# A change to a kernel

A Trainium2 kernel in raw Bass. Each change is traced through the code before it is run; then its result is given, and at the end why.

## The inputs

From the reference program:

~~~python
kernel_name = 'mk_perceiver_d1_seqx_r8_c9bd00'
~~~

The reference program's inputs, by name, type and shape:

~~~text
x: float32 [16, 32, 512]
ctx_4096: float32 [16, 512, 512]
L0_xattn_Wq: float32 [512, 512]
L0_xattn_Wk: float32 [512, 128]
L0_xattn_Wv: float32 [512, 128]
L0_xattn_Wo: float32 [512, 512]
L0_attn_Wq: float32 [512, 512]
L0_attn_Wk: float32 [512, 128]
L0_attn_Wv: float32 [512, 128]
L0_attn_Wo: float32 [512, 512]
L0_ffn_weight_q3: int8 [8192, 12]
L0_ffn_weight_norm: float32 [8192, 1]
L0_ffn_bias: float32 [512]
~~~

## The kernel

This version passes the check below. Parts that the changes do not touch are left out, as marked.

~~~python
from contextlib import ExitStack
import numpy as np
import concourse.bass as bass
from concourse import mybir
from concourse.alu_op_type import AluOpType as ALU
F32 = mybir.dt.float32
F32R = mybir.dt.float32r
BF16 = mybir.dt.bfloat16
I32 = mybir.dt.int32
U8 = mybir.dt.uint8
ACT = mybir.ActivationFunctionType
AX = mybir.AxisListType.X
P = 128
B, S, D, KEYS = 16, 32, 512, 512
HEADS, G, HD = 32, 8, 16
R = HEADS // G
KV = G * HD
C = D // P
KT = KEYS // P
TOK = B * S
TILES = TOK // P
BPT = P // S
GS = 32
SCALE = float(HD) ** -0.5
EPS = 1e-5
MASKED = -1e30
NGRP = D * TILES // GS
NTRIP = NGRP * GS // 8
CHUNKED = ("residual1", "queries", "keys_values")
STEPS = [(step, c) for step in ("residual1", "normalise1", "transpose1", "queries", "keys_values", "heads_to_columns",
                                "spread_values", "scores", "probabilities", "transpose_probabilities", "attend",
# ... lines 32 to 49 left out
STACK = SLOTS * HD
HALF = G // 2
MROWS = 3 * HALF
ROWS = STACK + MROWS
VW = HD + 1
TILE = 32
def constants():
    inv = (1.0 / np.float32(10000.0) ** (np.arange(0, HD, 2, dtype=np.float32)[: HD // 2] / np.float32(HD))).astype(np.float32)
    ang = np.arange(S, dtype=np.float32)[:, None] * inv[None, :]
    cos, sin = np.cos(ang).astype(np.float32), np.sin(ang).astype(np.float32)
    rope = np.stack([np.concatenate([cos, cos], 1), np.concatenate([-sin, sin], 1)], 1)
    rope = np.tile(rope, (P // S, 1, 1)).astype(np.float32)
    t = np.arange(P) % S
# ... lines 63 to 77 stand in the diff
        def sb(name, shape, dt=F32):
            return ctx.enter_context(nc.sbuf_tensor(name, shape, dt))
        def sem(name):
            return ctx.enter_context(nc.semaphore(name))
        ident = sb("ident_sb", [P, P])
        ident_h = sb("ident_h", [P, P], BF16)
# ... lines 84 to 90 stand in the diff
        wkv_l = sb("wkv_l", [P, 2, C, KV], F32R)
        swq_h, swq_l, wT_h, wT_l = (sb(name, [P, C, D], F32R) for name in ("swq_h", "swq_l", "wT_h", "wT_l"))
        cx = sb("cx", [P, 2, KT, D])
        cT_h = sb("cT_h", [P, C, KEYS], F32R)
        cT_l = sb("cT_l", [P, C, KEYS], F32R)
        kparts = sb("kparts", [P, 2, 3, KEYS], BF16)
        kres = sb("kres", [P, KEYS])
        vT = sb("vT", [P, KEYS])
        vaug = sb("vaug", [P, 4, KT, G, VW])
        kstack = sb("kstack", [P, 4, G, KEYS], BF16)
        qstack = sb("qstack", [P, G, 4, P], BF16)
        zeros = sb("zeros", [P, KEYS], BF16)
        negmax = sb("negmax", [P, 2, G])
        maxres = sb("maxres", [P, 2, HALF])
        mwide = sb("mwide", [P, 2, P], BF16)
        mparts = mwide[:, :, STACK:ROWS].rearrange("p h (k j) -> p h k j", k=3)
        rden = sb("rden", [P, 2, G])
        o_raw = sb("o_raw", [P, 2, P])
        o_sb = sb("o_sb", [P, 2, G, HD])
        oT = sb("oT", [P, TILES, R, P])
        xs = sb("xs", [P, TILES, D])
        st = sb("st", [P, TILES, 6])
        mv = sb("mv", [P, TILES, 2])
        rstd = sb("rstd", [P, TILES])
        q3 = sb("q3_sb", [P, TILES, D // GS * 3], I32)
        wnorm = sb("wnorm", [P, 2, NGRP])
        region = sb("region", [P, 11264])
# ... lines 118 to 128 left out
        xh = xh.rearrange("p (t n) -> p t n", t=TILES)
        qparts = qparts.bitcast(BF16).rearrange("p (k b r t) -> p k b r t", k=3, b=B, r=R)
# ... lines 131 to 133 left out
        by_tile = lambda words: words.rearrange("p (t n) -> p t n", t=TILES)
# ... lines 135 to 137 left out
        v2 = by_tile(region[:, 10752:11264])
        old_cx = cx[:].rearrange("p i a d -> p (i a d)")
        old_raw = wkv_raw[:].rearrange("p i c n -> p (i c n)")
        old_kstack = kstack[:].rearrange("p i g n -> p (i g n)").bitcast(F32)
        xnT_h, xnT_l = cT_h, cT_l
        wo = old_cx[:, 0:2048].rearrange("p (r n) -> p r n", r=R)
        swq = old_cx[:, 2048:4096].rearrange("p (c n) -> p c n", c=C)
        q_rot = by_tile(old_cx[:, 2048:4096])
        o2T = q_rot.rearrange("p t (r b n) -> p t r b n", r=R, b=BPT)
        rotk_b = by_tile(old_raw[:, 0:512])
        k2T = by_tile(old_raw[:, 512:1024])
        kbd = by_tile(region[:, 0:4096]).rearrange("p t (b g k) -> p t b g k", b=BPT, g=G)
        p2 = by_tile(old_kstack[:, 0:4096]).rearrange("p t (b g k) -> p t b g k", b=BPT, g=G)
# ... lines 151 to 157 stand in the diff
        qbytes = scratch[:, 0:3 * NTRIP].bitcast(I32).rearrange("p (n k) -> p n k", k=3)
        qvals = scratch[:, 3 * NTRIP:11 * NTRIP].bitcast(I32).rearrange("p (n k) -> p n k", k=8)
        wq_dg = qstack[:].rearrange("p g i n -> p (g i n)").bitcast(F32).rearrange("p (c r n) -> p c r n", c=C, r=R)
        bits = scratch[:, 11 * NTRIP:15 * NTRIP].bitcast(I32).rearrange("p (k n) -> p k n", k=4)
        def bank(name):
            return ctx.enter_context(nc.psum_tensor(name, [P, 512], F32))
        b_t = bank("b_t")
        b_x = bank("b_x")
        b_k = bank("b_k")
        b_v = bank("b_v")
        b_s = bank("b_s")
        b_c = [bank(f"b_c{i}") for i in range(2)]
        b_d = bank("b_d")
        b_y = (b_x, b_s)
        b_tx = (b_t, b_x)
        o_rows = b_d[:, 2 * P:4 * P]
        o_cols = b_d[:, 2 * P:3 * P]
        m_rows = b_d[:, 3 * P:3 * P + P // 2].bitcast(BF16)
        b_first = (b_t, b_x, b_s, b_c[0])
        bank_x, bank_y = (b_k, b_t, b_c[0], b_x), (b_v, b_s, b_c[1], b_d)
        names = """first_half wk_loaded wv_loaded consts_loaded ident_loaded x_loaded xwq_loaded sel_loaded packed_loaded
            wk_high wv_high wk_split wv_split first_queries identh_ready ones_ready ctx_transposed ctx_high ctx_low k_summed v_chunk k_high k_res
            k_mid k_low vT_ready v_transposed v_ready s_ready max_ready mpart_high mpart_res mpart_mid mpart_ready
            m_transposed mrows_ready st_ready exp_ready pv_ready oraw_ready oraw_transposed rden_ready o_ready o_transposed oT_ready
# ... lines 182 to 189 stand in the diff
        (first_half, wk_loaded, wv_loaded, consts_loaded, ident_loaded, x_loaded, xwq_loaded, sel_loaded, packed_loaded,
         wk_high, wv_high, wk_split, wv_split, first_queries, identh_ready, ones_ready, ctx_transposed, ctx_high, ctx_low, k_summed, v_chunk, k_high, k_res,
         k_mid, k_low, vT_ready, v_transposed, v_ready, s_ready, max_ready, mpart_high, mpart_res, mpart_mid, mpart_ready,
         m_transposed, mrows_ready, st_ready, exp_ready, pv_ready, oraw_ready, oraw_transposed, rden_ready, o_ready, o_transposed, oT_ready,
# ... lines 194 to 201 stand in the diff
            [sem(f"{name}{i + 1}") for i in range(2)] for name in ("ln_stats", "ln_aggr", "ln_var", "ln_std", "ln_rstd", "xn_ready"))
        ctx_loaded = [sem(f"ctx_loaded{i}") for i in range(2)]
        kstack_loaded = [sem(f"kstack_loaded{i}") for i in range(4)]
        qstack_loaded = [sem(f"qstack_loaded{i}") for i in range(4)]
        LAST, TRIPS = B + 1, 3
        def slots(eng, slot, start, trips=TRIPS):
            for n in range(start):
                slot(n, 0)
            with eng.Fori(0, trips) as trip:
                for n in range(start, start + 4):
                    slot(n, trip)
            for n in range(start + 4 * trips, LAST + 1):
                slot(n, 0)
        def looped(trip):
            return not isinstance(trip, int)
        def live(m, trip):
            return looped(trip) or 0 <= m < B
        def wait(eng, semaphore, per, m, extra, trip):
# ... lines 220 to 232 left out
        def splits_keys(n, g, trip):
            return g == 1 and (looped(trip) or 1 <= n < B - 1)
# ... lines 235 to 241 left out
        def weight_chunk(n, g):
            if n == B - 2 and g in (2, 4, 6):
                return g // 2 - 1
            return C - 1 if (n, g) == (B - 1, 0) else None
# ... lines 246 to 264 left out
        def _(sp):
            def load_ctx(m, trip):
                sp.dma_start(cx[:, m % 2], ctx_d[4 * trip + m].rearrange("(p a) d -> p a d", a=KT)).then_inc(ctx_loaded[m % 2], 16)
            def stack_keys(m, part):
                for s in range(SLOTS):
                    if K_PART[s] == part:
                        sp.dma_start(kstack[HD * s:HD * s + HD, m % 4], kparts[:, m % 2, part]).then_inc(kstack_loaded[m % 4], 16)
            def stack_queries(m, trip):
                for s in range(SLOTS):
                    sp.dma_start(qstack[HD * s:HD * s + HD, :, m % 4],
                                 qparts[:, Q_PART[s], 4 * trip + m].rearrange("p r t -> p (r t)")).then_inc(qstack_loaded[m % 4], 16)
            def opening():
                first, half = ctx_d[0].rearrange("(p a) d -> p a d", a=KT), D // 2
                sp.dma_start(cx[:, 0, :, 0:half], first[:, :, 0:half]).then_inc(first_half, 16)
                sp.dma_start(wkv_raw[:, 0], xwk_d.rearrange("(c p) m -> p c m", p=P)).then_inc(wk_loaded, 16)
                sp.dma_start(cx[:, 0, :, half:D], first[:, :, half:D]).then_inc(ctx_loaded[0], 16)
                sp.dma_start(wkv_raw[:, 1], xwv_d.rearrange("(c p) m -> p c m", p=P)).then_inc(wv_loaded, 16)
                sp.dma_start(xs[:], xf).then_inc(x_loaded, 16)
                sp.dma_start(xwq, xwq_d.rearrange("(c p) n -> p c n", p=P)).then_inc(xwq_loaded, 16)
                load_ctx(1, 0)
                sp.wait_ge(ctx_transposed, C)
                load_ctx(2, 0)
                sp.dma_start(q3[:], q3_d.rearrange("(t p g) k -> p t (g k)", t=TILES, p=P)).then_inc(packed_loaded, 16)
                sp.dma_start(wnorm[:, 0].rearrange("p (t g) -> p t g", t=TILES),
                             norm_d.rearrange("(t p g) a -> p t (g a)", t=TILES, p=P)).then_inc(packed_loaded, 16)
                for part, done in enumerate((k_high, k_mid, k_low)):
                    sp.wait_ge(done, 1)
                    stack_keys(0, part)
                for part, done in enumerate((q_high, q_mid, q_low)):
                    sp.wait_ge(done, R)
                    for s in range(SLOTS):
                        if Q_PART[s] == part:
                            sp.dma_start(qstack[HD * s:HD * s + HD].rearrange("p g b n -> p g (b n)"),
                                         qparts[:, part, 0:4].rearrange("p b r t -> p (b r t)")).then_inc(first_queries, 16)
            def slot(n, trip):
# ... lines 300 to 302 left out
                if looped(trip):
                    passed, transposed, split = (
                        sp.snap(step * trip + base) for step, base in
# ... lines 306 to 308 left out
                if live(n + 3, trip):
                    sp.wait_ge(ctx_transposed, transposed)
                    load_ctx(n + 3, trip)
                if live(m, trip):
                    if not looped(trip) and m == 2:
                        sp.wait_ge(unpacked, 1)
                        for i in (2, 3):
                            sp.dma_start(kstack[STACK:ROWS, i].bitcast(I32), sel_d).then_inc(sel_loaded, 16)
                        sp.wait_ge(sel_loaded, 64)
                    for part, done in enumerate((k_high, k_mid, k_low)):
                        sp.wait_ge(done, split)
                        stack_keys(m, part)
                if live(n + 2, trip) and (looped(trip) or n >= 2):
                    sp.wait_ge(st_ready, passed)
# ... lines 323 to 329 stand in the diff
                    for i, w in enumerate((swk_d, swv_d)):
                        sp.dma_start(swkv[:, i], w.rearrange("(c p) n -> p c n", p=P)).then_inc(swkv_loaded, 16)
                    sp.wait_ge(ctx_transposed, C * (B - 1))
                    for g in range(G):
                        sp.dma_start(wo[HD * g:HD * g + HD],
                                     xwo_d[R * HD * g:R * HD * (g + 1)].rearrange("(r d) n -> d r n", r=R)).then_inc(weights_loaded, 16)
                if n == B - 2:
                    sp.wait_ge(ctx_transposed, C * B)
                    sp.dma_start(swq, swq_d.rearrange("(c p) n -> p c n", p=P)).then_inc(swq_loaded, 16)
                    sp.wait_ge(qstack_loaded[(B - 1) % 4], 16 * SLOTS * (B // 4 - 1))
                    for g in range(G):
                        sp.dma_start(swo[HD * g:HD * g + HD],
# ... lines 342 to 347 stand in the diff
            sp.wait_ge(out_stored, 16 * TILES)
        @block.gpsimd
        def _(pool):
            nc.gpsimd.memset(vaug[:, :, :, :, HD:VW], 1.0).then_inc(ones_ready, 1)
            nc.gpsimd.memset(mwide[:], 0.0).then_inc(mwide_ready, 1)
            nc.gpsimd.memset(zeros[:], 0.0).then_inc(zeros_ready, 1)
            pool.wait_ge(mwide_ready, 1)
            pool.wait_ge(zeros_ready, 1)
            def key_parts(m, trip):
                wait(pool, k_res, 1, m, 1, trip)
                wait_ring(pool, kstack_loaded, m - 2, trip, SLOTS)
                nc.gpsimd.tensor_tensor(kparts[:, m % 2, 1], kres[:], zeros[:], ALU.add).then_inc(k_mid, 1)
                wait(pool, k_mid, 1, m, 1, trip)
                nc.gpsimd.tensor_tensor(kparts[:, m % 2, 2], kres[:], kparts[:, m % 2, 1], ALU.subtract).then_inc(k_low, 1)
            def max_parts(m, half, trip):
                nm = negmax[:, m % 2, HALF * half:HALF * half + HALF]
                wait(pool, max_ready, G, m, HALF * (half + 1), trip)
                wait(pool, m_transposed, 2, m - 1, half + 1, trip)
                nc.gpsimd.tensor_tensor(mparts[:, half, 0], nm, zeros[:, 0:HALF], ALU.add).then_inc(mpart_high, 1)
# ... lines 367 to 369 left out
                nc.gpsimd.tensor_tensor(mparts[:, half, 1], maxres[:, half], zeros[:, 0:HALF], ALU.add).then_inc(mpart_mid, 1)
                wait(pool, mpart_mid, 2, m, half + 1, trip)
                nc.gpsimd.tensor_tensor(mparts[:, half, 2], maxres[:, half], mparts[:, half, 1], ALU.subtract).then_inc(mpart_ready, 1)
            def slot(n, trip):
# ... lines 374 to 378 left out
                    max_parts(n, 0, trip)
                if n == 1:
                    pool.wait_ge(unpacked, 1)
                    nc.gpsimd.tensor_tensor(wide, wide, wnorm[:, 1].unsqueeze(2).to_broadcast([P, NGRP, GS]), ALU.mult).then_inc(w_step, 1)
                if n == 2:
                    pool.wait_ge(w_step, 1)
                    nc.gpsimd.tensor_tensor(wide, wide, wnorm[:, 0].unsqueeze(2).to_broadcast([P, NGRP, GS]), ALU.subtract).then_inc(w_ready, 1)
                for g in range(G):
                    early(n, g, steps)
            def queries(t):
                pool.wait_ge(sq_turned, t + 1)
# ... lines 390 to 405 stand in the diff
            def transpose2(t):
                pool.wait_ge(xn_ready[1], t + 1)
                nc.gpsimd.tensor_tensor(xs[:, t], xs[:, t], bias[:], ALU.add).then_inc(x2b_ready, 1)
            nothing = lambda t: None
            steps = {step: nothing for step, _ in STEPS}
            steps.update(queries=queries, keys_values=keys_values, heads_to_columns=heads_to_columns,
                         probabilities=probabilities, transpose2=transpose2)
            wide = wnat.rearrange("p (n k) -> p n k", k=GS)
            def opening():
                pool.wait_ge(wv_high, 1)
                nc.gpsimd.tensor_tensor(wkv_l[:, 1], wkv_raw[:, 1], wkv_h[:, 1].bitcast(F32), ALU.subtract).then_inc(wv_split, 1)
# ... lines 417 to 424 left out
                nc.gpsimd.tensor_scalar(wnorm[:, 1], wnorm[:, 0], 2.0, None, ALU.mult).then_inc(w_scaled, 1)
# ... lines 426 to 431 left out
        def _(act):
            act.dma_start(ident[:], ident_d).then_inc(ident_loaded, 16)
            for i in range(2):
                act.dma_start(kstack[STACK:ROWS, i].bitcast(I32), sel_d).then_inc(sel_loaded, 16)
# ... lines 436 to 441 left out
            def max_rows(m, half, trip):
                wait(act, m_transposed, 2, m, half + 1, trip)
                if live(m - 1, trip):
                    wait(act, pv_ready, 2, m - 1, half + 1, trip)
                nc.scalar.activation(qstack[STACK:ROWS, HALF * half:HALF * half + HALF, m % 4],
                                     m_rows[STACK:ROWS].unsqueeze(1).to_broadcast([MROWS, HALF, P]),
                                     ACT.Copy).then_inc(mrows_ready, 1)
            def slot(n, trip):
                for g in range(G):
                    if splits_keys(n, g, trip):
                        key_high(n + 1, trip)
                    if g == 6 and live(n - 2, trip):
                        m = n - 2
                        wait(act, o_transposed, 1, m, 1, trip)
                        tile = m // BPT + trip
                        nc.scalar.activation(oT[:, tile, :, S * (m % BPT):S * (m % BPT) + S],
# ... lines 458 to 469 left out
                    if g == 2 and live(n - 2, trip):
                        m = n - 2
                        wait(act, pv_ready, 2, m, 2, trip)
# ... lines 473 to 481 left out
                    if live(n - 1, trip):
                        m = n - 1
                        wait(act, st_ready, G, m, g + 1, trip)
                        wait(act, pv_ready, 2, m - 1, g // HALF + 1, trip)
# ... lines 486 to 493 left out
            def transposed(t, norm):
                act.wait_ge((xn_transposed, xn2_transposed)[norm], t + 1)
                nc.scalar.activation(xnT_h[:, t], (bank_y, bank_x)[norm][t][:], ACT.Copy).then_inc((xnT_high, xnT2_high)[norm], 1)
            def split_weights(piece):
                if piece == 0:
                    act.wait_ge(v_chunk, C * B)
# ... lines 500 to 506 left out
            def heads_to_columns(t):
                act.wait_ge(q_transposed, t + 1)
                nc.scalar.activation(q2T[:, t].rearrange("p b (r t) -> p r b t", r=R),
                                     bank_x[t][:].rearrange("p (r b t) -> p r b t", r=R, b=BPT), ACT.Copy).then_inc(q2T_ready, 1)
                act.wait_ge(k_transposed, t + 1)
                nc.scalar.activation(k2T[:, t], bank_y[t][:, 0:P], ACT.Copy).then_inc(k2T_ready, 1)
            def scores(t):
                for half in range(2):
                    act.wait_ge(ss_shifted, 2 * t + half + 1)
                    pair = p2[:, t, 2 * half:2 * half + 2]
                    nc.scalar.activation(pair, pair, ACT.Exp, scale=SCALE).then_inc(p2_ready, 1)
            def transpose_probabilities(t):
                for half in range(2):
                    act.wait_ge(p_transposed, 2 * t + half + 1)
                    nc.scalar.activation(pT2[:, t, 2 * half:2 * half + 2], (bank_x, bank_y)[half][t][:].rearrange("p (b h n) -> p b h n", b=2, h=2),
                                         ACT.Copy).then_inc(pT2_ready, 1)
            def attend(t):
                act.wait_ge(so_summed, t + 1)
                nc.scalar.activation(o2T[:, t].rearrange("p r b t -> p b r t"),
                                     bank_x[t][:].rearrange("p (b r t) -> p b r t", b=BPT, r=R), ACT.Copy).then_inc(o2T_ready, 1)
            nothing = lambda t: None
            steps = {step: nothing for step, _ in STEPS}
            steps.update(residual1=lambda t: deviation(t, 0), transpose1=lambda t: transposed(t, 0), heads_to_columns=heads_to_columns,
                         scores=scores, transpose_probabilities=transpose_probabilities, attend=attend,
# ... lines 531 to 535 left out
            def query_high(r):
                act.wait_ge(q_summed, r + 1)
                nc.scalar.activation(qparts[:, 0, :, r], b_c[r % 2][:].rearrange("p (b t) -> p b t", t=S), ACT.Copy).then_inc(q_high, 1)
            def query_mid(r):
                act.wait_ge(q_res, r + 1)
                nc.scalar.activation(qparts[:, 1, :, r], xh[:, r].rearrange("p (b t) -> p b t", t=S), ACT.Copy).then_inc(q_mid, 1)
            def opening():
# ... lines 543 to 552 left out
                nc.scalar.activation(ident_h[:], ident[:], ACT.Copy).then_inc(identh_ready, 1)
# ... lines 554 to 561 left out
                for t in range(TILES):
# ... lines 563 to 581 left out
        def _(dve):
            nc.vector.memset(b_d[:], 0.0).then_inc(pv_zero, 1)
            def normalise(m, trip):
                acc = o_rows.rearrange("p (g v) -> p g v", v=TILE)
                wait(dve, oraw_transposed, 1, m, 1, trip)
                nc.vector.reciprocal(rden[:, m % 2], acc[:, :, HD]).then_inc(rden_ready, 1)
                wait(dve, rden_ready, 1, m, 1, trip)
                nc.vector.tensor_tensor(o_sb[:, m % 2], acc[:, :, 0:HD],
                                        rden[:, m % 2].unsqueeze(2).to_broadcast([P, G, HD]), ALU.mult).then_inc(o_ready, 1)
            def key_residue(m, trip):
                wait(dve, k_high, 1, m, 1, trip)
                wait(dve, k_low, 1, m - 1, 1, trip)
                nc.vector.tensor_tensor(kres[:], b_k[:], kparts[:, m % 2, 0], ALU.subtract).then_inc(k_res, 1)
            def copy_values(m, trip):
                wait(dve, v_transposed, 1, m, 1, trip)
                nc.vector.tensor_copy(vaug[:, m % 4, :, :, 0:HD],
                                      b_v[:].rearrange("p (a g d) -> p a g d", a=KT, g=G)).then_inc(v_ready, 1)
            def slot(n, trip):
                for g in range(G):
                    if live(n, trip):
                        wait(dve, s_ready, G, n, g + 1, trip)
                        if g % HALF == 0:
                            wait(dve, mpart_res, 2, n - 2, g // HALF + 1, trip)
# ... lines 605 to 624 left out
            def unpack(piece):
# ... lines 626 to 641 left out
                if piece == 5:
                    dve.wait_ge(unpack_step, 13)
                    nc.vector.tensor_scalar(wnat, qvals.rearrange("p n k -> p (n k)"), 1.0 / 7.0, None, ALU.mult).then_inc(unpacked, 1)
# ... lines 645 to 648 left out
            def query_residue(r):
                dve.wait_ge(q_high, r + 1)
                nc.vector.tensor_tensor(xh[:, r].rearrange("p (b t) -> p b t", t=S),
                                        b_c[r % 2][:].rearrange("p (b t) -> p b t", t=S),
                                        qparts[:, 0, :, r], ALU.subtract).then_inc(q_res, 1)
            def query_low(r):
                dve.wait_ge(q_mid, r + 1)
                nc.vector.tensor_tensor(qparts[:, 2, :, r], xh[:, r].rearrange("p (b t) -> p b t", t=S),
                                        qparts[:, 1, :, r], ALU.subtract).then_inc(q_low, 1)
            def opening():
# ... lines 659 to 665 left out
                for t in range(TILES):
                    nc.vector.bn_stats(st[:, t], xs[:, t]).then_inc(ln1_step, 1)
                for t in range(TILES):
                    dve.wait_ge(ln1_step, t + 1)
                    nc.vector.bn_aggr(mv[:, t], st[:, t]).then_inc(ln1_step, 1)
                dve.wait_ge(ln1_step, 2 * TILES)
# ... lines 672 to 675 left out
                dve.wait_ge(ln1_step, 2 * TILES + 1)
                for t in range(TILES):
                    nc.vector.tensor_scalar(xh[:, t], xs[:, t], mv[:, t, 0:1], rstd[:, t:t + 1], ALU.subtract, ALU.mult).then_inc(xh_ready, 1)
# ... lines 679 to 684 left out
                query_residue(0)
                context(1, 2)
                query_low(0)
                query_residue(1)
                context(1, 3)
                query_low(1)
                unpack(0)
                for r in (2, 3):
                    query_residue(r)
                    query_low(r)
                key_residue(1, 0)
# ... lines 696 to 702 stand in the diff
                nc.vector.bn_stats(st[:, t], xs[:, t]).then_inc(ln_stats[norm], 1)
                dve.wait_ge(ln_stats[norm], t + 1)
                nc.vector.bn_aggr(mv[:, t], st[:, t]).then_inc(ln_aggr[norm], 1)
                dve.wait_ge(ln_aggr[norm], t + 1)
                nc.vector.tensor_scalar(mv[:, t, 1:2], mv[:, t, 1:2], EPS, None, ALU.add).then_inc(ln_var[norm], 1)
            def normalise_rows(t, norm):
                dve.wait_ge(ln_std[norm], t + 1)
                if t == 0 and norm == 0:
                    dve.wait_ge(qstack_loaded[(B - 1) % 4], 16 * SLOTS * (B // 4 - 1))
                nc.vector.reciprocal(rstd[:, t:t + 1], rstd[:, t:t + 1]).then_inc(ln_rstd[norm], 1)
                dve.wait_ge(ln_rstd[norm], t + 1)
                nc.vector.tensor_scalar(xn[:, t], xs[:, t], mv[:, t, 0:1], rstd[:, t:t + 1], ALU.subtract, ALU.mult).then_inc(xn_ready[norm], 1)
            def transposed(t, norm):
                dve.wait_ge((xnT_high, xnT2_high)[norm], t + 1)
                nc.vector.tensor_tensor(xnT_l[:, t], (bank_y, bank_x)[norm][t][:], xnT_h[:, t].bitcast(F32),
# ... lines 718 to 726 left out
            def turn(src, a, b, shape, cs, sn, done):
                nc.vector.tensor_tensor(a, src, cs.to_broadcast(shape + [HD]), ALU.mult)
                nc.vector.tensor_tensor(b[..., 0:HD // 2], src[..., HD // 2:HD], sn[..., 0:HD // 2].to_broadcast(shape + [HD // 2]), ALU.mult)
                nc.vector.tensor_tensor(b[..., HD // 2:HD], src[..., 0:HD // 2], sn[..., HD // 2:HD].to_broadcast(shape + [HD // 2]), ALU.mult).then_inc(done, 1)
            cos = rope[:, 0].unsqueeze(1)
            sin = rope[:, 1].unsqueeze(1)
            def queries(t):
                dve.wait_ge(sq_summed, t + 1)
                count(dve, q_rot_ready, t - 1)
                a, b = (v.rearrange("p (r g d) -> p r g d", r=R, g=G) for v in (q_rot[:, t], rotq_b[:, t % 2]))
                turn(bank_x[t][:].rearrange("p (g r d) -> p r g d", g=G, r=R), a, b, [P, R, G], cos.unsqueeze(1), sin.unsqueeze(1), sq_turned)
            def keys_values(t):
                dve.wait_ge(skv_summed, t + 1)
# ... lines 740 to 750 stand in the diff
                    src = (bank_x, bank_y)[half][t][:].rearrange("p (b g k) -> p b g k", b=2, g=G)
                    top = smax[:, t, 2 * half:2 * half + 2]
                    dve.wait_ge(ss_summed, k + 1)
                    nc.vector.tensor_reduce(top, src, AX, ALU.max).then_inc(smax_ready, 1)
                    dve.wait_ge(smax_ready, k + 1)
                    nc.vector.tensor_tensor(p2[:, t, 2 * half:2 * half + 2], src, top.unsqueeze(3).to_broadcast([P, 2, G, S]), ALU.subtract).then_inc(ss_shifted, 1)
            def probabilities(t):
                dve.wait_ge(p2_ready, 2 * t + 2)
                nc.vector.tensor_reduce(ssum[:, t], p2[:, t], AX, ALU.add).then_inc(ssum_ready, 1)
                dve.wait_ge(ssum_ready, t + 1)
                nc.vector.reciprocal(ssum[:, t], ssum[:, t]).then_inc(rsum_ready, 1)
            def feed_forward(t):
                dve.wait_ge(x2b_ready, t + 1)
                dve.wait_ge(ffn_summed, t + 1)
                nc.vector.tensor_tensor(xn[:, t], bank_y[t][:], xs[:, t], ALU.add).then_inc(out_ready, 1)
            nothing = lambda t: None
# ... lines 767 to 773 stand in the diff
            late(steps)
        @block.tensor
        def _(pe):
            def ctx_part(m, c, a, trip):
                if a == 0:
                    if c == 0:
                        wait_ring(pe, ctx_loaded, m, trip)
                    wait(pe, ctx_low, C, m, c - 1, trip)
                    if not looped(trip) and (m, c) == (1, 1):
                        pe.wait_ge(xhT_ready, 1)
                piece = nc.tensor.transpose(b_tx[c % 2][:, P * a:P * a + P], cx[:, m % 2, a, P * c:P * c + P], ident[:])
                if a == KT - 1:
                    piece.then_inc(ctx_transposed, 1)
            def weight_part(c, t):
                if t == 0:
                    pe.wait_ge(w_ready, 1)
                    pe.wait_ge(ctx_low, C * B)
                    count(pe, wT_ready, c - 1)
                at = D * t + P * c
                piece = nc.tensor.transpose(b_tx[c % 2][:, P * t:P * t + P], wnat[:, at:at + P], ident[:])
                if t == TILES - 1:
# ... lines 795 to 799 left out
            def project(m, which, c, trip):
# ... lines 801 to 806 left out
                last = nc.tensor.matmul(out, wkv_h[:, which, c], cT_l[:, c], start=False, stop=(c == C - 1))
                if which == 1:
                    last.then_inc(v_chunk, 1)
                elif c == C - 1:
                    last.then_inc(k_summed, 1)
# ... lines 812 to 815 left out
            def times_v(m, half, trip):
                wait(pe, exp_ready, G, m, HALF * (half + 1), trip)
# ... lines 818 to 822 left out
                for a in range(KT):
                    for j in range(HALF):
                        g = HALF * half + j
                        last = nc.tensor.matmul(b_d[TILE * j:TILE * j + VW, P * half:P * half + P], vaug[:, m % 4, a, g],
                                                pT[:, g, a], start=(a == 0), stop=(a == KT - 1))
                last.then_inc(pv_ready, 1)
# ... lines 829 to 833 left out
            def slot(n, trip):
                for g in range(G):
# ... lines 836 to 842 left out
                    if g == 4 and live(n + 1, trip):
                        wait(pe, vT_ready, 1, n + 1, 1, trip)
                        for a in range(KT):
                            last = nc.tensor.transpose(b_v[:, P * a:P * a + P], vT[:, P * a:P * a + P], ident[:])
                        last.then_inc(v_transposed, 1)
# ... lines 848 to 850 left out
                    for second in range(2):
                        ctx_ahead(n, g, second, trip)
                        if n == B - 2:
# ... lines 854 to 857 left out
                    if g == 3 and live(n - 2, trip):
# ... lines 859 to 862 left out
                        for half in range(2):
                            last = nc.tensor.transpose(o_rows[:, P * half:P * half + P], o_raw[:, half], ident[:])
                        last.then_inc(oraw_transposed, 1)
                    if g == 5 and live(n - 2, trip):
                        wait(pe, o_ready, 1, n - 2, 1, trip)
                        nc.tensor.transpose(o_cols, o_sb[:, n % 2].rearrange("p g d -> p (g d)"), ident[:]).then_inc(o_transposed, 1)
                    if live(n - 1, trip):
# ... lines 870 to 873 left out
                        if g % HALF == 0:
                            wait(pe, mrows_ready, 2, m, g // HALF + 1, trip)
                        for a in range(KT):
                            last = nc.tensor.matmul(b_c[g % 2][:, P * a:P * a + P], kstack[0:ROWS, m % 4, g, P * a:P * a + P],
                                                    qstack[0:ROWS, g, m % 4], start=True, stop=True)
                        last.then_inc(st_ready, 1)
# ... lines 880 to 894 left out
            def rows_by(lhsT, weight, chunks, out, done):
                for c in range(chunks):
                    last = nc.tensor.matmul(out, lhsT(c), weight(c), start=(c == 0), stop=(c == chunks - 1))
                last.then_inc(done, 1)
            def three_passes(x_h, x_l, w_h, w_l, out, done, chunks=range(C)):
                for c in chunks:
                    for i, (x, w) in enumerate(((x_h, w_h), (x_h, w_l), (x_l, w_h))):
                        last = nc.tensor.matmul(out, x[:, P * c:P * c + P], w(c), start=(c == 0 and i == 0), stop=(c == C - 1 and i == 2))
                if c == C - 1:
                    last.then_inc(done, 1)
            def residual1(t, r):
                pe.wait_ge(oT_ready, BPT * (t + 1))
                if t == 0 and r == 0:
                    pe.wait_ge(weights_loaded, 16 * G)
                for semaphore, value in ((k_res, B), (wT_ready, C), (exp_ready, G * B))[t:t + 1]:
                    pe.wait_ge(semaphore, value)
                last = nc.tensor.matmul(bank_x[t][:], oT[:, t, r], wo[:, r], start=(r == 0), stop=(r == R - 1))
                if r == R - 1:
                    last.then_inc(wo_summed, 1)
            def transpose_rows(t, norm):
                pe.wait_ge(xn_ready[norm], t + 1)
                for semaphore, value in ((v_ready, B), (max_ready, G * B), (exp_ready, G * B))[t:t + 1] if norm == 0 else ():
                    pe.wait_ge(semaphore, value)
                for c in range(C):
                    last = nc.tensor.transpose((bank_y, bank_x)[norm][t][:, P * c:P * c + P], xn[:, t, P * c:P * c + P], ident[:])
                last.then_inc((xn_transposed, xn2_transposed)[norm], 1)
            def queries(t, c):
                pe.wait_ge(xnT_ready, t + 1)
                pe.wait_ge(swq_ready, C)
                three_passes(xnT_h[:, t], xnT_l[:, t], lambda c: swq_h[:, c], lambda c: swq_l[:, c], bank_x[t][:], sq_summed, (c,))
            def keys_values(t, c):
                pe.wait_ge(xnT_ready, t + 1)
                pe.wait_ge(swkv_ready, 2)
                three_passes(xnT_h[:, t], xnT_l[:, t], lambda c: wkv_h[:, :, c], lambda c: wkv_l[:, :, c],
                             bank_y[t][:, 0:2 * KV].rearrange("p (i n) -> p i n", i=2), skv_summed, (c,))
            def heads_to_columns(t):
                pe.wait_ge(q_rot_ready, t + 1)
                for r in range(R):
                    last = nc.tensor.transpose(bank_x[t][:, P * r:P * r + P], q_rot[:, t, P * r:P * r + P], ident[:])
                last.then_inc(q_transposed, 1)
# ... lines 935 to 950 stand in the diff
                    for i in range(2):
                        last = nc.tensor.matmul(out[:, G * S * i:G * S * (i + 1)], q2T[:, t, 2 * half + i],
                                                kbd[:, t, 2 * half + i].rearrange("p g k -> p (g k)"), start=False, stop=(i == 1))
                    last.then_inc(ss_summed, 1)
            def transpose_probabilities(t):
                pe.wait_ge(p2_scaled, t + 1)
                for half in range(2):
                    for x in range(4):
                        b, h = 2 * half + x // 2, x % 2
                        last = nc.tensor.transpose((bank_x, bank_y)[half][t][:, P * x:P * x + P],
                                                   p2[:, t, b, HALF * h:HALF * h + HALF].rearrange("p g k -> p (g k)"), ident[:])
# ... lines 962 to 967 stand in the diff
                                                vbd[:, t, b, KV // 2 * h:KV // 2 * (h + 1)], pT2[:, t, b, h], start=True, stop=True)
                last.then_inc(so_summed, 1)
            def residual2(t):
                if t == 0:
                    pe.wait_ge(tail_weights_loaded, 16 * G)
                pe.wait_ge(o2T_ready, t + 1)
                rows_by(lambda r: o2T[:, t, r].rearrange("p b t -> p (b t)"), lambda r: swo[:, r], R, bank_y[t][:], swo_summed)
            def feed_forward(t):
                pe.wait_ge(xnT2_ready, t + 1)
                pe.wait_ge(wT_ready, C)
                three_passes(xnT_h[:, t], xnT_l[:, t], lambda c: wT_h[:, c], lambda c: wT_l[:, c], bank_y[t][:], ffn_summed)
            nothing = lambda t: None
# ... lines 980 to 986 stand in the diff
                for _ in range(passes):
                    nc.tensor.matmul(b_c[1][:], zeros[:, 0:P], zeros[:], start=True, stop=True)
            def first_context(c):
                if c % 2 == 0:
                    pe.wait_ge((first_half, ctx_loaded[0])[c // 2], 16)
                for a in range(KT):
                    last = nc.tensor.transpose(b_first[c][:, P * a:P * a + P], cx[:, 0, a, P * c:P * c + P], ident[:])
                last.then_inc(ctx_transposed, 1)
            def first_queries_of(r):
                pe.wait_ge(xhT_ready, TILES)
                pe.wait_ge(wq_ordered, C)
                count(pe, q_res, r - 1)
                for c in range(C):
                    last = nc.tensor.matmul(b_c[r % 2][:], wq_dg[:, c, r], xhT[:, c], start=(c == 0), stop=(c == C - 1))
                last.then_inc(q_summed, 1)
# ... lines 1002 to 1004 left out
            def opening():
# ... lines 1006 to 1021 left out
                for t in range(TILES):
                    pe.wait_ge(xh_ready, t + 1)
                    for c in range(C):
                        last = nc.tensor.transpose((b_x, b_s, *b_c)[t][:, P * c:P * c + P], xh[:, t, P * c:P * c + P], ident[:])
                    last.then_inc(xh_transposed, 1)
                pe.wait_ge(vT_ready, 1)
                for a in range(KT):
                    last = nc.tensor.transpose(b_v[:, P * a:P * a + P], vT[:, P * a:P * a + P], ident[:])
                last.then_inc(v_transposed, 1)
# ... lines 1031 to 1047 left out
def kernel(**inputs):
# ... lines 1049 to 1061 left out
    out = nc.dram_tensor("out_dram", (B, S, D), F32, kind="ExternalOutput").ap()
# ... lines 1063 to 1065 left out
~~~

## The check

Each version is built for the chip and then run in the instruction-level simulator with its race detector on. The run must end, and the outputs must be finite and agree with the reference within bounds. A version can fail by a data race, a semaphore race, a deadlock, NaN or inf, wrong values, a read of memory that it has not written, or a refusal by the build. The simulator fills memory that was never written with NaN and refuses most reads of bytes that still belong to an earlier tile.

## Change 1, to the kernel above

~~~diff
--- before.py
+++ after.py
@@ -63,15 +63,14 @@
     causal = np.where(np.arange(2 * G * S)[None, :] % S <= t[:, None], 0.0, MASKED).astype(np.float32)
     causal = np.ascontiguousarray((causal.view(np.uint32) >> 16).astype(np.uint16)).view(np.int32)
     group_of_row = (np.arange(P)[:, None] // HD == np.arange(G)[None, :]).astype(np.float32)
-    batch_of_row = (np.arange(P)[:, None] // S == np.arange(BPT)[None, :]).astype(np.float32)
     pair = 0x3F803F80
     sel = np.zeros((MROWS, G, KEYS // 2), np.int32)
     for row in range(MROWS):
         sel[row, np.arange(G) % HALF == row % HALF] = pair
-    return {"rope": rope, "causal": causal, "group_mask": group_of_row, "batch_mask": batch_of_row,
+    return {"rope": rope, "causal": causal, "group_mask": group_of_row,
             "sel": sel, "ident": np.eye(P, dtype=np.float32)}
 def perceiver(nc, x_d, ctx_d, xwq_d, xwk_d, xwv_d, xwo_d, swq_d, swk_d, swv_d, swo_d, q3_d, norm_d, bias_d,
-              rope_d, causal_d, group_mask_d, batch_mask_d, sel_d, ident_d, out_d):
+              rope_d, causal_d, group_mask_d, sel_d, ident_d, out_d):
     xf = x_d.rearrange("b s d -> (b s) d").rearrange("(t p) d -> p t d", p=P)
     of = out_d.rearrange("b s d -> (b s) d").rearrange("(t p) d -> t p d", p=P)
     with ExitStack() as ctx:
@@ -84,7 +83,6 @@
         rope = sb("rope_sb", [P, 2, HD])
         causal = sb("causal_sb", [P, 2 * G * S], BF16)
         group_mask = sb("group_mask_sb", [P, G])
-        batch_mask = sb("batch_mask_sb", [P, BPT])
         bias = sb("bias_sb", [P, D])
         wkv_raw = sb("wkv_raw", [P, 2, C, KV])
         wkv_h = sb("wkv_h", [P, 2, C, KV], F32R)
@@ -151,7 +149,6 @@
         pT2 = by_tile(old_kstack[:, 4096:8192]).rearrange("p t (b h n) -> p t b h n", b=BPT, h=2)
         vbd = by_tile(vaug[:].rearrange("p i a g d -> p (i a g d)")[:, 0:2048]).rearrange("p t (b n) -> p t b n", b=BPT)
         q2T = by_tile(qstack[:].rearrange("p g i n -> p (g i n)").bitcast(F32)).rearrange("p t (b n) -> p t b n", b=BPT)
-        spread = kres[:].rearrange("p (b j k) -> p b j k", b=BPT, j=HALF)
         smax = sb("smax", [P, TILES, BPT, G])
         ssum = sb("ssum", [P, TILES, BPT, G])
         scratch = kstack[:, 2:4].rearrange("p a g n -> p (a g n)").bitcast(F32)
@@ -182,8 +179,8 @@
             ln1_step ln1_var ln1_std xh_ready xh_transposed xhT_ready q_summed q_high q_res q_mid q_low
             wq_ordered zeros_ready mwide_ready unpack_step unpacked w_scaled w_step w_ready w_transposed wT_high wT_ready swq_high swq_ready swkv_high swkv_ready pv_zero weights_loaded swkv_loaded swq_loaded tail_weights_loaded
             wo_summed x1_ready xn_transposed xnT_high xnT_ready
-            sq_summed sq_turned q_rot_ready skv_summed sk_turned v2_ready k_rot_ready q_transposed q2T_ready spread_ready
-            v_spread vbd_ready k_transposed k2T_ready kbd_ready ss_summed smax_ready ss_shifted p2_ready ssum_ready rsum_ready
+            sq_summed sq_turned q_rot_ready skv_summed sk_turned v2_ready k_rot_ready q_transposed q2T_ready vbd_zero
+            vbd_loaded k_transposed k2T_ready kbd_ready ss_summed smax_ready ss_shifted p2_ready ssum_ready rsum_ready
             p2_scaled p_transposed pT2_ready so_summed o2T_ready swo_summed x2_ready xn2_transposed xnT2_high xnT2_ready x2b_ready
             ffn_summed out_ready out_stored"""
         sems = {name: sem(name) for name in names.split()}
@@ -194,8 +191,8 @@
          ln1_step, ln1_var, ln1_std, xh_ready, xh_transposed, xhT_ready, q_summed, q_high, q_res, q_mid, q_low,
          wq_ordered, zeros_ready, mwide_ready, unpack_step, unpacked, w_scaled, w_step, w_ready, w_transposed, wT_high, wT_ready, swq_high, swq_ready, swkv_high, swkv_ready, pv_zero, weights_loaded, swkv_loaded, swq_loaded, tail_weights_loaded,
          wo_summed, x1_ready, xn_transposed, xnT_high, xnT_ready,
-         sq_summed, sq_turned, q_rot_ready, skv_summed, sk_turned, v2_ready, k_rot_ready, q_transposed, q2T_ready, spread_ready,
-         v_spread, vbd_ready, k_transposed, k2T_ready, kbd_ready, ss_summed, smax_ready, ss_shifted, p2_ready, ssum_ready, rsum_ready,
+         sq_summed, sq_turned, q_rot_ready, skv_summed, sk_turned, v2_ready, k_rot_ready, q_transposed, q2T_ready, vbd_zero,
+         vbd_loaded, k_transposed, k2T_ready, kbd_ready, ss_summed, smax_ready, ss_shifted, p2_ready, ssum_ready, rsum_ready,
          p2_scaled, p_transposed, pT2_ready, so_summed, o2T_ready, swo_summed, x2_ready, xn2_transposed, xnT2_high, xnT2_ready, x2b_ready,
          ffn_summed, out_ready, out_stored) = (sems[name] for name in names.split())
         ln_stats, ln_aggr, ln_var, ln_std, ln_rstd, xn_ready = (
@@ -323,7 +320,7 @@
                     stack_queries(n + 2, trip)
             def load_weights(n):
                 if n == B - 4:
-                    for dst, src in ((rope, rope_d), (causal.bitcast(I32), causal_d), (group_mask, group_mask_d), (batch_mask, batch_mask_d)):
+                    for dst, src in ((rope, rope_d), (causal.bitcast(I32), causal_d), (group_mask, group_mask_d)):
                         sp.dma_start(dst[:], src).then_inc(consts_loaded, 16)
                     sp.dma_start(bias[:], bias_d.partition_broadcast(P)).then_inc(consts_loaded, 16)
                 if n == B - 3:
@@ -342,6 +339,14 @@
                                      swo_d[R * HD * g:R * HD * (g + 1)].rearrange("(r d) n -> d r n", r=R)).then_inc(tail_weights_loaded, 16)
             opening()
             slots(sp, slot, 2, trips=2)
+            sp.wait_ge(vbd_zero, 1)
+            for t in range(TILES):
+                sp.wait_ge(v2_ready, t + 1)
+                for b in range(BPT):
+                    blocks = vbd[:, t, b].rearrange("p (h j d) -> p h j d", h=2, j=HALF)
+                    values = v2[:, t].rearrange("p (h j d) -> p h j d", h=2, j=HALF)
+                    for j in range(HALF):
+                        sp.dma_start(blocks[S * j:S * j + S, :, j], values[S * b:S * b + S, :, j]).then_inc(vbd_loaded, 16)
             for t in range(TILES):
                 sp.wait_ge(out_ready, t + 1)
                 sp.dma_start(of[t], xn[:, t]).then_inc(out_stored, 16)
@@ -390,16 +395,16 @@
                 nc.gpsimd.tensor_tensor(q_rot[:, t], q_rot[:, t], rotq_b[:, t % 2], ALU.add).then_inc(q_rot_ready, 1)
             def keys_values(t):
                 if t == 0:
-                    pool.wait_ge(k_low, B)
-                    nc.gpsimd.tensor_copy(spread, ident[:].rearrange("p (b k) -> p b k", b=BPT).unsqueeze(2).to_broadcast([P, BPT, HALF, S])
-                                          ).then_inc(spread_ready, 1)
-                    pool.wait_ge(consts_loaded, 80)
+                    pool.wait_ge(consts_loaded, 64)
                 pool.wait_ge(sk_turned, t + 1)
                 nc.gpsimd.tensor_tensor(k_rot[:, t], k_rot[:, t], rotk_b[:, t], ALU.add).then_inc(k_rot_ready, 1)
             def heads_to_columns(t):
                 pool.wait_ge(k2T_ready, t + 1)
                 nc.gpsimd.tensor_tensor(kbd[:, t], k2T[:, t].rearrange("p (b k) -> p b k", b=BPT).unsqueeze(2).to_broadcast([P, BPT, G, S]),
                                         group_mask[:].unsqueeze(1).unsqueeze(3).to_broadcast([P, BPT, G, S]), ALU.mult).then_inc(kbd_ready, 1)
+                if t == 0:
+                    pool.wait_ge(pv_ready, 2 * B)
+                    nc.gpsimd.memset(vbd, 0.0).then_inc(vbd_zero, 1)
             def probabilities(t):
                 pool.wait_ge(rsum_ready, t + 1)
                 nc.gpsimd.tensor_tensor(p2[:, t], p2[:, t], ssum[:, t].unsqueeze(3).to_broadcast([P, BPT, G, S]), ALU.mult).then_inc(p2_scaled, 1)
@@ -696,7 +701,7 @@
             def residual(t, norm):
                 if t == 0 and norm == 0:
                     dve.wait_ge(w_transposed, C)
-                    dve.wait_ge(consts_loaded, 80)
+                    dve.wait_ge(consts_loaded, 64)
                 dve.wait_ge((wo_summed, swo_summed)[norm], t + 1)
                 nc.vector.tensor_tensor(xs[:, t], (bank_x, bank_y)[norm][t][:], xs[:, t], ALU.add).then_inc((x1_ready, x2_ready)[norm], 1)
                 dve.wait_ge((x1_ready, x2_ready)[norm], t + 1)
@@ -740,11 +745,6 @@
                 src, a, b = (v.rearrange("p (g d) -> p g d", g=G) for v in (bank_y[t][:, 0:KV], k_rot[:, t], rotk_b[:, t]))
                 turn(src, a, b, [P, G], cos, sin, sk_turned)
                 nc.vector.tensor_copy(v2[:, t], bank_y[t][:, KV:2 * KV]).then_inc(v2_ready, 1)
-            def spread_values(t):
-                dve.wait_ge(v_spread, t + 1)
-                nc.vector.tensor_tensor(vbd[:, t].rearrange("p b (h j d) -> p (b h) j d", h=2, j=HALF),
-                                        bank_x[t][:].rearrange("p (x j d) -> p x j d", j=HALF, d=HD),
-                                        batch_mask[:].unsqueeze(1).unsqueeze(3).to_broadcast([P, 2 * BPT, HALF, HD]), ALU.mult).then_inc(vbd_ready, 1)
             def scores(t):
                 for half in range(2):
                     k = 2 * t + half
@@ -767,7 +767,7 @@
             steps = {step: nothing for step, _ in STEPS}
             steps.update(residual1=lambda t: residual(t, 0), normalise1=lambda t: normalise_rows(t, 0),
                          transpose1=lambda t: transposed(t, 0), transpose2=lambda t: transposed(t, 1), queries=queries,
-                         keys_values=keys_values, spread_values=spread_values, scores=scores, probabilities=probabilities,
+                         keys_values=keys_values, scores=scores, probabilities=probabilities,
                          residual2=lambda t: residual(t, 1), normalise2=lambda t: normalise_rows(t, 1), feed_forward=feed_forward)
             opening()
             slots(dve, slot, 2)
@@ -935,16 +935,8 @@
                 pe.wait_ge(k_rot_ready, t + 1)
                 pe.wait_ge(v2_ready, t + 1)
                 nc.tensor.transpose(bank_y[t][:, 0:P], k_rot[:, t], ident[:]).then_inc(k_transposed, 1)
-            def spread_values(t):
-                pe.wait_ge(q2T_ready, t + 1)
-                pe.wait_ge(spread_ready, 1)
-                for b in range(BPT):
-                    last = nc.tensor.matmul(bank_x[t][:, P * b:P * b + P], spread[:, b].rearrange("p j k -> p (j k)"), v2[:, t],
-                                            start=True, stop=True)
-                last.then_inc(v_spread, 1)
             def scores(t):
                 pe.wait_ge(kbd_ready, t + 1)
-                pe.wait_ge(vbd_ready, t + 1)
                 for half in range(2):
                     out = (bank_x, bank_y)[half][t]
                     nc.tensor.matmul(out[:], ident_h[:], causal[:], start=True, stop=False)
@@ -962,6 +954,7 @@
                     last.then_inc(p_transposed, 1)
             def attend(t):
                 pe.wait_ge(pT2_ready, 2 * t + 2)
+                pe.wait_ge(vbd_loaded, 16 * BPT * HALF * (t + 1))
                 for b in range(BPT):
                     for h in range(2):
                         last = nc.tensor.matmul(bank_x[t][KV // 2 * h:KV // 2 * (h + 1), P * b:P * b + P],
@@ -980,7 +973,7 @@
             steps = {step: nothing for step, _ in STEPS}
             steps["residual1", "chunks"], steps["queries", "chunks"], steps["keys_values", "chunks"] = residual1, queries, keys_values
             steps.update(transpose1=lambda t: transpose_rows(t, 0),
-                         heads_to_columns=heads_to_columns, spread_values=spread_values, scores=scores,
+                         heads_to_columns=heads_to_columns, scores=scores,
                          transpose_probabilities=transpose_probabilities, attend=attend, residual2=residual2,
                          transpose2=lambda t: transpose_rows(t, 1), feed_forward=feed_forward)
             def warm(passes):
~~~

### Trace

1. The diff in order.
   - `constants`, the signature and the SBUF list lose `batch_mask`. The view `spread` over `kres` goes.
   - Semaphores `spread_ready`, `v_spread`, `vbd_ready` go; `vbd_zero`, `vbd_loaded` come.
   - `load_weights` issues one constant DMA fewer.
   - SP gains, after its slots, a loop of DMAs from `v2` to `vbd`.
   - Pool loses the `spread` copy and its `k_low` wait, waits `consts_loaded` at 64, and gains a `memset(vbd)` in `heads_to_columns(0)`.
   - DVE waits `consts_loaded` at 64 and loses `spread_values`.
   - PE loses `spread_values` (waits on `q2T_ready` and `spread_ready`) and the `vbd_ready` wait in `scores`. `attend` gains a wait on `vbd_loaded`.

2. Constants count. The loop now has `rope`, `causal`, `group_mask`, and then `bias`: 4 DMAs, 64. Both printed waits read 64, which is the full total, so no partial count arises. The argument list built inside `kernel` is left out.

3. Does the new layout equal the old one? Old: the matmul gives row `32j+k` the value `v2[32b+k, n]`, and `batch_mask[p, j']` keeps only `j' = p//32`. New: `blocks[S*j:S*j+S, :, j]` takes `values[S*b:S*b+S, :, j]`. For b=1, j=2, rows 64..95 at (h, 2, d) receive `v2` rows 32..63 at (h, 2, d), with all else zero from the memset. This is the same block diagonal. Each side is [32, 2, 16] fp32, partitions come from dim 0, and the last dim is contiguous. The shapes and values hold.

4. Bytes. `vaug` has 4*4*8*17 = 2176 words per partition and `vbd` covers 2048 of them, 512 per tile. The memset covers all four tiles before any DMA, since SP waits `vbd_zero` at 1. The off-diagonal bytes are therefore written. Operand legality: a Pool memset on SBUF and SP DMAs from SBUF to SBUF without a cast are both allowed.

5. Could the memset overrun a reader of `vaug`? Its readers are the `times_v` matmuls, two increments of `pv_ready` per batch. `pool.wait_ge(pv_ready, 2 * B)` is 32, the final value. DVE's `copy_values` writes come before those matmuls. No race there.

6. `v2` source. DVE's `tensor_copy(v2[:, t], ...)` increments `v2_ready` and SP waits `t + 1`. With one DVE increment per tile, the wait at 1, 2, 3, 4 names the right tile each time. Any later user of `region[:, 10752:11264]` would have to be in left-out lines.

7. Removed waits. PE `scores(t)` reads `q2T[:, t]` and overwrites `bank_x[t]`, which ACT reads for `q2T`; the direct `q2T_ready` wait is gone. What remains is `kbd_ready`, after Pool's wait on `k2T_ready`, which ACT increments after the `q2T` activation. ACT is a strict FIFO, though the Trainium skill's VectorE page warns that a same-engine read-after-write is not safe from order alone. Here the later activation also sits behind `k_transposed`, and the reader waits on that later instruction's completion. The kernel uses the same form in `turn`, where the third operation alone carries `done` for three writes. The remaining risk is small. `bank_y[t]` is covered by `k2T_ready` directly.

8. Removed `k_low` wait on Pool: it guarded only the overwrite of `kres` by `spread`, and that write has gone. The step name `spread_values` stays in `STEPS` and maps to `nothing`.

9. Deadlock? Pool increments `kbd_ready` for tile 0 before blocking on `pv_ready` 32. SP reaches the DMA loop only after all its slots, and PE's `attend` comes after `scores`. Trouble would need PE to wait for a later Pool result before its last `times_v`. ACT consumes `pv_ready` of m at g=2 of slot m+2, so the last PV falls early in slot B+1. The placement of tail steps in `early` is left out; a tile needs 4 residual, 4 query and 4 key/value chunks first, which suggests it comes later. No cycle is shown.

10. Now `vbd_loaded` by number. Per tile there are BPT*HALF = 16 DMAs, each 16, so 256. The waits in `attend` are 256, 512, 768, 1024. SP runs tile 0's 16 DMAs and then `sp.wait_ge(v2_ready, 2)`, then tile 1's 16 DMAs on the same semaphore. Nothing on SP waits for `vbd_loaded` 256 in between. Question: can tile 1's increments help meet the 256 wait while a tile 0 DMA is unfinished?

11. The DMA page of the Trainium skill states that completion is not FIFO per issuing engine and that two DMAs in flight on one semaphore let a wait pass before the earlier has landed; one semaphore per in-flight slot is needed. A count of 256 can then be 15 DMAs of tile 0 plus one of tile 1, with a block of tile 0's `vbd` still zero.

12. Does anything else hold tile 1's DMAs until `attend(0)` has passed its wait? Only `v2_ready` 2 gates them, from DVE `keys_values(1)`, which follows PE's `keys_values(1)`. That would order them only if PE ran `attend(0)` before `keys_values(1)`. The order in `late` is left out. The printed lines point to interleaved tiles: each tile has its own pair in `bank_x` and `bank_y`, `rotq_b` alternates by `t % 2`, and `transpose_rows` waits for `v_ready`, `max_ready`, `exp_ready` on tiles 0, 1, 2. `attend` lies several steps after `keys_values`, and the DMAs start only after the memset behind the last PV, when `v2_ready` may already be 2 or more.

13. The other DMA semaphores contrast: `ctx_loaded` is split by parity, `kstack_loaded` and `qstack_loaded` by four, `first_half` is apart from `ctx_loaded[0]`, and the printed waits on `weights_loaded`, `tail_weights_loaded` and `consts_loaded` are for the full total. `vbd_loaded` alone is waited on at intermediate totals with further DMAs free to issue.

14. Weighing. Layout, zeroing, the constants total and the lost `q2T_ready` wait hold. Deadlock is not shown. The fault expected first is the wait for 256 in `attend(0)`, which increments of tile 1's DMAs can meet; a stale read of `vbd` is its consequence and ranks behind it. The doubt left is the unseen tile skew. The forecast is a semaphore race on `vbd_loaded`.

Verdict before the run: it fails with a semaphore race (chance of passing: 17 in 100).

### Result

The version failed with a semaphore race.

~~~text
SemaphoreRace: PE (I-4832) waits for semaphore $191 vbd_loaded >= 256, which can be met by SP (I-421) (incremented it to 16), SP (I-422) (incremented it to 32), SP (I-423) (incremented it to 48), SP (I-424) (incremented it to 64), SP (I-425) (incremented it to 80), SP (I-426) (incremented it to 96), SP (I-427) (incremented it to 112), SP (I-428) (incremented it to 128), SP (I-429) (incremented it to 144), SP (I-430) (incremented it to 160), SP (I-431) (incremented it to 176), SP (I-432) (incremented it to 192), SP (I-433) (incremented it to 208), SP (I-434) (incremented it to 224), SP (I-435) (incremented it to 240), SP (I-436) (incremented it to 256) and also by SP (I-443) (incremented it to 352), SP (I-444) (incremented it to 368), SP (I-445) (incremented it to 384), SP (I-446) (incremented it to 400), SP (I-447) (incremented it to 416), SP (I-448) (incremented it to 432), SP (I-449) (
~~~

## Trying a fix

Steps 10 to 12 found it: I-421 to I-436 bring `vbd_loaded` to 256, while I-443 to I-449, from 352 on, belong to tile 1 and issue unhindered; the message is cut there. SP must see each tile's total before issuing the next tile, without another semaphore.

~~~diff
--- before.py
+++ after.py
@@ -348,4 +348,5 @@
                     for j in range(HALF):
                         sp.dma_start(blocks[S * j:S * j + S, :, j], values[S * b:S * b + S, :, j]).then_inc(vbd_loaded, 16)
+                sp.wait_ge(vbd_loaded, 16 * BPT * HALF * (t + 1))
             for t in range(TILES):
                 sp.wait_ge(out_ready, t + 1)
~~~

Each later tile's increments now come after the increments that the previous total counted, so `attend` waits for 256, 512, 768 and 1024 without a race. SP waits only on its own issued DMAs, and its output stores already follow the loop, so no cycle arises. The remaining risk is a fault hidden by the first: the removed `q2T_ready` wait, a left-out user of `v2`'s words, or the Pool's wait for `pv_ready` 32. Each looks small. Chance of passing: 86 in 100.

The patched version passed the check.

The pass confirms that the one added wait removes the race, and shows no deadlock; it was not run on a chip. It cures the fault but adds more order than needed: one tile's DMAs can no longer be in flight with the next tile's. "SP must see each tile's total" is too strong even without another semaphore, since ordering the next tile's DMAs after PE's wait would also serve, and "issue unhindered" is false: `sp.wait_ge(v2_ready, t + 1)` gates them. The wait after tile 3 protects no count.

## Why change 1 failed

The DMA page of the Trainium skill gives the rule: completion is not FIFO per issuing engine, and DMAs in flight on one semaphore can fill each other's count. Before the change one DVE instruction per tile wrote `vbd` and incremented `vbd_ready`, so its count named the tile. By that page a chip could be harmed: PE could read blocks that still hold the memset's zeros.

The trace in hindsight. The forecast was right, and steps 10 and 11 decided it. Step 12 rested on the left-out order in `late` and inferred interleaved tiles from bank use; the message settles that doubt. Step 11's separate semaphores are one remedy, and ordering the groups is another, as the patched version shows. Steps 6 and 9 rested partly on unseen lines. The patched version keeps the loop and the memset, so the check found no fault there. Step 7's loss of the direct `q2T_ready` wait stands there too, without objection from the simulator; that says nothing about a chip.

To carry over. When a change issues several groups of DMAs on one semaphore and waits for an intermediate total, check that the next group cannot be issued before that total has been reached or that wait has passed; if it can, give each group its own semaphore, or make the issuer wait, before it issues the next, for the group's total or for a signal that follows the wait on it.
